# A change to a kernel

A Trainium2 kernel in raw Bass. Each change is traced through the code before it is run; then its result is given, and at the end why.

## The inputs

From the reference program:

~~~python
kernel_name = 'mk_macaron_d2_jaxref_r8_895da4'
~~~

The reference program's inputs, by name, type and shape:

~~~text
L0_attn_x: float32 [8, 256, 128]
L0_attn_qkv_w: float32 [384, 128]
L0_attn_qkv_b: float32 [384]
L0_attn_out_w: float32 [128, 128]
L0_attn_out_b: float32 [128]
L0_attn_decay_alpha: float32 [16]
L0_ffn_wqkv: float32 [2, 128, 1536]
L0_ffn_q_scale: float32 [2, 64]
L0_ffn_k_scale: float32 [2, 64]
L0_ffn_wo: float32 [2, 512, 128]
L0_ffn_ln_g: float32 [2, 128]
L0_ffn_ln_b: float32 [2, 128]
L0_ffn_w1: float32 [2, 128, 682]
L0_ffn_b1: float32 [2, 682]
L0_ffn_w2: float32 [2, 341, 128]
L0_ffn_b2: float32 [2, 128]
L1_attn_w_qkv: float32 [128, 384]
L1_attn_b_qkv: float32 [384]
L1_attn_w_gate: float32 [128, 128]
L1_attn_b_gate: float32 [128]
L1_attn_w_proj: float32 [128, 128]
L1_attn_b_proj: float32 [128]
L1_attn_ln_g: float32 [128]
L1_attn_ln_b: float32 [128]
L1_ffn_Ws1: float32 [128, 512]
L1_ffn_bs1: float32 [512]
L1_ffn_Ws2: float32 [256, 128]
L1_ffn_bs2: float32 [128]
L1_ffn_We1: float32 [12, 128, 768]
L1_ffn_be1: float32 [12, 768]
L1_ffn_We2: float32 [12, 384, 128]
L1_ffn_be2: float32 [12, 128]
L1_ffn_Wr: float32 [128, 12]
L1_ffn_br: float32 [12]
~~~

## The kernel

This version passes the check below. Parts that the changes do not touch are left out, as marked.

~~~python
from collections import namedtuple
from contextlib import ExitStack
import concourse.bass as bass
import itertools
import numpy as np
from concourse import mybir
F32 = mybir.dt.float32
U32 = mybir.dt.uint32
F16 = mybir.dt.float16
BF16 = mybir.dt.bfloat16
ALU = mybir.AluOpType
ACT = mybir.ActivationFunctionType
AX_X = mybir.AxisListType.X
P = 128
D = 128
NBATCH, SEQ = 8, 256
NT = NBATCH * SEQ // P
CH = 512
NCH = NT * P // CH
CT = CH // P
DEPTH, LH, LD, WIN = 2, 8, 64, 64
INNER = LH * LD
HID = int(D * 4 * 2 / 3)
HCH = [(0, 128), (128, 128), (256, HID - 256)]
QK_SCALE = 8.0
AH, AD, ABLK = 16, 8, 32
E, HS, HR, TAU = 12, 2 * D, 3 * D, 1.5
NEG = -1e25
LN_EPS, DEN_EPS = 1e-5, 1e-6
ARENA = 25002
NXT = (2 * NT * P) // P + E
NU = (2 * NT * P - P) // P + E
def quarter(q):
    return (NU - q + 3) // 4
V_BE1, V_BS1, V_B1, V_LG, V_LB, V_QKVB, V_LQKVB, V_LGATE, V_LNG, V_LNB, V_N = (
    0, 72, 76, 88, 90, 92, 95, 98, 99, 100, 101)
SEMS = """
inv_b stored inv_ps st_y2 st_y3 ld_x zeroed wt_ready ld_first ld_pe ld_late ld_w vec_ps ph_pe ph_act ph_dve
ph_pool x_new stats_raw stats_ready p_self rs_ready ln_done ln_ps q_ps k_ps v_ps vx1 sqk_done rq_ab rk_ab
qr_ready kadd_ready vx0 ssk_raw ss_ready rn_ready kr_ready qT_ps qT_ready kT_ps kT_ready v_ready sim_ready
mx_ready smax_ready exp_done rden_ready probs_ready pT_ps pT_ready pv_done o_ready y_ps x1_done m_stats m_raw
# ... lines 42 to 48 stand in the diff
Semaphores = namedtuple("Semaphores", SEMS)
def rotary_tables():
    f = np.float32
    half = np.arange(0, LD, 2, dtype=f)
    inv = f(1.0) / np.power(f(10000.0), half / f(LD)).astype(f)
    t = np.arange(SEQ, dtype=f)
    fr = (t[:, None] * inv[None, :]).astype(f)
    fr = np.concatenate([fr, fr], -1)
    base = ((half + f(0.4 * LD)) / f(1.4 * LD)).astype(f)
    power = ((t - SEQ // 2) / f(WIN // 2)).astype(f)
    sc = np.power(base[None, :].astype(f), power[:, None]).astype(f)
    sc = np.concatenate([sc, sc], -1)
    sign = np.concatenate([-np.ones(LD // 2, f), np.ones(LD // 2, f)])
    cos, sin = np.cos(fr).astype(f), np.sin(fr).astype(f) * sign
    tabs = np.stack([QK_SCALE * cos * sc, QK_SCALE * sin * sc, cos / sc, sin / sc]).astype(f)
    return np.ascontiguousarray(tabs.reshape(4, 2, P, LD).transpose(2, 0, 1, 3))
def constants():
    i, j = np.arange(P)[:, None], np.arange(P)[None, :]
    f = np.float32
    band0 = np.where((j <= i) & (i - j <= WIN), 0, NEG).astype(f)
    key1 = np.where(i < WIN, np.where(j < WIN, P + j, j), P + j)
    band1 = np.where((key1 <= i + P) & (i + P - key1 <= WIN), 0, NEG).astype(f)
    part = np.arange(P)
    g, r1, u = part // 32, part // 8 % 4, part % 8
    acon = np.zeros((P, 12 + 4 * AH), f)
    atab = np.zeros((P, 2, 4, SEQ), f)
    pos = np.arange(SEQ)
    blk, loc = pos // ABLK, pos % ABLK - ABLK // 2
    for r in range(4):
        acon[:, r] = r1 == r
        acon[:, 4 + r] = r1 == (r + 1) % 4
        acon[:, 8 + r] = r1 == (r + 2) % 4
        acon[part, 12 + r * AH + 4 * g + r] = 1
        for b in range(SEQ // ABLK):
            side = np.sign(blk - b)
            atab[(r1 == (r + 1) % 4) & (u == b), 0, r] = -(ABLK * abs(blk - b) + side * loc) * (side != 0)
            atab[(r1 == (r + 1) % 4) & (u == b), 1, r] = blk == b
            atab[(r1 == (r + 2) % 4) & (u == b), 0, r] = blk == b
            atab[(r1 == (r + 2) % 4) & (u == b), 1, r] = np.sign(b - blk) * loc
        atab[(r1 == (r + 3) % 4) & (u == 0), 1, r] = -1
    tri = (i <= j).astype(f)
# ... lines 90 to 104 left out
def build(nc, a, out):
    with ExitStack() as ctx:
# ... lines 107 to 123 left out
        vec = sb("vec", [P, V_N])
        mhalf = sb("mhalf", [P, NT])
        ebase = sb("ebase", [P, NT])
        qs_row = sb("qs_row", [P, DEPTH, LD])
        ks_row = sb("ks_row", [P, DEPTH, LD])
        b2_row = sb("b2_row", [P, DEPTH, D])
# ... lines 130 to 146 left out
        arena = sb("arena", [P, ARENA])
        def cut(start, *shape):
            n = int(np.prod(shape))
            assert start + n <= ARENA
            v = arena[:, start:start + n]
            names = "abcd"[:len(shape)]
            if len(shape) > 1:
                sizes = dict(zip(names[1:], shape[1:]))
                v = v.rearrange(f"p ({' '.join(names)}) -> p {' '.join(names)}", **sizes)
            return v
        wqkv = cut(18432, DEPTH, 3 * INNER)
        wo = cut(21504, DEPTH, 4, D)
        w1 = cut(22528, 2 * HID)
        w2 = cut(23210, DEPTH, 3, D)
        rtab = cut(23978, DEPTH, 4, 2, LD)
# ... lines 162 to 166 left out
        kT = [cut(n * 1024, 4, SEQ) for n in range(2)]
        qT = [cut(2048 + n * 1024, 4, SEQ) for n in range(2)]
        vv = [cut(4096 + n * 1024, 2, INNER) for n in range(2)]
        vx = [cut(6144 + n * 512, INNER) for n in range(2)]
        rab = cut(7168, 4, INNER)
        sq = cut(9216, 2, INNER)
        qr = cut(10240, INNER)
        kadd = cut(10752, INNER)
        kr = cut(11264, INNER)
# ... lines 176 to 181 left out
        sm = [sb(f"sm{n}", [P, 2, SEQ]) for n in range(2)]
# ... lines 183 to 193 left out
        gl = sb("gl", [P, 3, CH])
        act_b = sb("act_b", [P, 3, CH])
# ... lines 196 to 198 left out
        vs = cut(0, NT, AH, 32)
        qTa, kTa = cut(8192, NT * P), cut(10240, NT * P)
        qs, ks = cut(12288, 2, 4, SEQ), cut(14336, 2, 4, SEQ)
        atab = cut(16384, 2, 4, SEQ)
        apick = sb("apick", [P, 4, AH])
        acoef = sb("acoef", [P, 3, 4])
        aon = [x1b[:, :], xs[:, :]]
        aoT = [hn[:, :], hT2[:, :]]
        def flat(t):
            return t[:, :, :].rearrange("p a b -> p (a b)")
        gl_flat, act_flat = flat(gl), flat(act_b)
        mpad = act_flat[:, 0:1024].rearrange("p (r t c) -> p r t c", r=4, t=2)
        oraw = [v[:, 1024:1312].rearrange("p (r t g d) -> p r t g d", r=4, t=2, g=4)
                for v in (gl_flat, act_flat)]
        oT_flat = flat(oT)
        aos = [oT_flat[:, n * SEQ:(n + 1) * SEQ] for n in range(2)]
        arec = ss[:, :, :].rearrange("p a (b g) -> p (a b) g", g=4).rearrange("p (r t) g -> p r t g", t=2)
        def alphaD(h):
            return gl_flat[:, h * ABLK:(h + 1) * ABLK]
        def aP(n, g):
            k = 4 * (n % 2) + g
            return flat((sm[0], sm[1], pA[0], pA[1], pB[0], pB[1])[k]) if k < 6 else pT[k - 6][:, :]
        def halves(t):
            return [t[:, n * NT * E:(n + 1) * NT * E].rearrange("p (t e) -> p t e", e=E) for n in range(2)]
        oh = halves(flat(pA[0]))
        both, lg = halves(flat(pA[1]))
        tot, pre0 = halves(flat(pB[0]))
        pre1, place = halves(flat(pB[1]))
        prod, wtmp = halves(pT[0])
        need = pT[1][:, 0:E * NT].rearrange("p (e t) -> p e t", e=E)
        top = sb("top", [P, NT, 8])
        idx = sb("idx", [P, NT, 8], U32)
        idf = sb("idf", [P, NT, 2])
        rw = sb("rw", [P, NT, 4])
        wc = sb("wc", [P, 2, NT])
        wT = sb("wT", [P, CH])
        iota16 = sb("iota16", [P, NXT + P], F16)
        ntile = sb("ntile", [P, E])
        etile = sb("etile", [P, 2, E])
        ecmp = sb("ecmp", [P, NXT, E])
        tef = sb("tef", [P, 2, NXT])
        te = sb("te", [P, NXT], U32)
        posf = sb("posf", [P, 2, NT])
        pos = sb("pos", [P, 2, 2, NT], U32)
        posh = sb("posh", [P, 2, 2, NT])
        code = sb("code_sb", [P, 2, NT])
# ... lines 245 to 258 stand in the diff
        z0, z1 = flat(pB[0]), flat(pB[1])
        z2, noT = pT[0][:, :], pT[1][:, :]
        osb = sm[0][:, :, :].rearrange("p a (b d) -> p (a b) d", d=P)
        vA = [cut(E * 5 * HR, CT, D + 1), act_flat[:, 0:CT * (D + 1)].rearrange("p (t d) -> p t d", d=D + 1)]
        am = [flat(sm[1])[:, 0:384], cut(E * 5 * HR + 516, 384)]
        ndr = sb("ndr", [P, 2, CT])
        u_rows = nc.dram_tensor("u_rows", [NT * P, D], F32, kind="Internal").ap()
        y_rows = nc.dram_tensor("y_rows", [2 * NT * P + NXT * P, D], F32, kind="Internal").ap()
        block = ctx.enter_context(nc.Block())
        engines = ("pe", "act", "dve", "pool")
        done = {"pe": s.ph_pe, "act": s.ph_act, "dve": s.ph_dve, "pool": s.ph_pool}
        def phase_end(eng, me, k):
            eng.drain().then_inc(done[me], 1)
            for other in engines:
                if other != me:
                    eng.wait_ge(done[other], k)
            eng.sem_inc(s.passed, 1)
        def wait_apart(eng, sem, count):
            eng.wait_ge(sem, count)
            eng.sem_inc(s.passed, 1)
        def bc(ap, shape):
            return ap.broadcast_to(shape)
        def heads(ap):
            return ap.rearrange("p (h d) -> p h d", h=LH)
        def flipped(ap):
            return ap.rearrange("p (h a d) -> p h a d", h=LH, a=2)[:, :, ::-1, :]
        N_ZEROED = 3
        N_FIRST, N_PE, N_VEC, N_LATE = 4, 2, 26, 31
        def setup_sync(sp):
            def row(ap, n):
                return ap.rearrange("(o n) -> o n", o=1).broadcast_to([P, n])
            x_rows = a["L0_attn_x"].rearrange("b (t p) d -> p (b t) d", p=P)
            def x_chunk(c, sem):
                ts = slice(c * CT, (c + 1) * CT)
                sp.dma_start(X[:, ts, :], x_rows[:, ts, :]).then_inc(sem, 16)
            qkv = a["L0_ffn_wqkv"].rearrange("l k n -> k l n")
            x_chunk(0, s.ld_x)
            sp.dma_start(ident[:, :], a["ident"]).then_inc(s.ld_pe, 16)
            sp.dma_start(wqkv[:, 0, :], qkv[:, 0, :]).then_inc(s.ld_pe, 16)
            for c in range(1, NCH):
                x_chunk(c, s.ld_xr)
            first = [(rot[:, :, :, :], a["rot"])]
            for t, src in ((ks_row, a["L0_ffn_k_scale"]), (qs_row, a["L0_ffn_q_scale"])):
                first.append((t[:, :, :], src.rearrange("(o l) d -> o l d", o=1).broadcast_to([P, DEPTH, LD])))
# ... lines 303 to 309 left out
            vec_loads = [(vec_rows[V_BE1:V_BE1 + 72, :], a["L1_ffn_be1"].rearrange("e (c k) -> (e c) k", k=P)),
                         (vec_rows[V_BS1:V_BS1 + 4, :], a["L1_ffn_bs1"].rearrange("(c k) -> c k", k=P)),
# ... lines 312 to 317 left out
            for l in range(DEPTH):
# ... lines 319 to 330 left out
            late = [(b2_row[:, :, :], a["L0_ffn_b2"].rearrange("(o l) d -> o l d", o=1).broadcast_to([P, DEPTH, D])),
# ... lines 332 to 363 left out
        TABLES = {"k0": 1, "q0": 2, "casts": 3, "vec": 4, "l1": 5, "aw": 6}
# ... lines 365 to 380 left out
        def vec_out(dve):
            dve.wait_ge(s.vec_ps, 1)
            dve.tensor_copy(vec[:, :], BO[:, 0:V_N]).then_inc(s.wt_ready, 1)
            dve.wait_ge(s.wt_ready, TABLES["vec"])
            dve.tensor_scalar(vec[:, V_QKVB:V_QKVB + 1], vec[:, V_QKVB:V_QKVB + 1], AD ** -0.5, None, ALU.mult)
# ... lines 386 to 420 left out
        def xe_out(act, n, c, bank):
            w = NT * P // XE[n]
            act.wait_ge(s.ln_ps, XE_N[n] + c + 1)
            turned_out(act, uT[:, c * w:(c + 1) * w], bank[:, 0:w], True).then_inc(s.uT_ready, 1)
# ... lines 425 to 444 left out
        def lo_pe(pe, l, pb):
# ... lines 446 to 517 left out
            def pv(q):
# ... lines 519 to 524 left out
                if not n:
                    pe.wait_ge(s.wt_ready, TABLES["vec"])
                if n == 2 * NT:
                    pe.wait_ge(s.uT_ready, NCH + NBATCH)
# ... lines 529 to 642 left out
        def lo_act(act, l, pb):
# ... lines 644 to 670 left out
            def exps(q, x):
# ... lines 672 to 677 left out
                for u in range(4):
                    m = act.activation(pr[:, u * P:(u + 1) * P], BS[x][:, u * P:(u + 1) * P], ACT.Exp,
                                       bias=nb8[:, par, x, u:u + 1], scale=rn[:, q % 4, 0, 2 * u + x:2 * u + x + 1],
# ... lines 681 to 754 left out
        H = cut(14336, NT, D)
# ... lines 756 to 759 left out
        def ff_pe(pe, l, pb):
# ... lines 761 to 770 left out
            def up(b):
                pe.wait_ge(s.hT2_ready, hb + b + 1)
                for c, (h0, n) in enumerate(HCH):
                    if b:
                        pe.wait_ge(s.act_ready, 3 * (hb + b - 1) + c + 1)
                    elif c == 0:
                        pe.wait_ge(s.exp_done, 2 * (pb + 1) * NT)
                        pe.wait_ge(s.ld_w, 16 * (pb + 1))
# ... lines 779 to 826 left out
        def ff_dve(dve, l, pb, coef):
# ... lines 828 to 850 left out
            def act(b, c):
# ... lines 852 to 856 left out
                dve.scalar_tensor_tensor(act_of(b, c, n), MG[c][0:n, 0:SEQ], vec[0:n, r:r + 1], gl_of(b, c, n),
# ... lines 858 to 894 left out
        def ff_act(act, l, pb):
            hb = pb * NBATCH
            def gelu(b):
                for c, (h0, n) in enumerate(HCH):
                    act.wait_ge(s.up_ps, 3 * (hb + b) + c + 1)
                    r = l * 6 + V_B1 + 3 + c
                    act.activation(gl_of(b, c, n), MG[c][0:n, SEQ:2 * SEQ], ACT.Gelu, bias=vec[0:n, r:r + 1])\
                        .then_inc(s.gelu_done, 1)
            def h_out(b):
                act.wait_ge(s.hnT_ps, hb + b + 1)
                act.activation(hT2[:, :], MT[:, 0:SEQ], ACT.Identity, bias=vec[:, l + V_LB:l + V_LB + 1],
                               scale=vec[:, l + V_LG:l + V_LG + 1]).then_inc(s.hT2_ready, 1)
# ... lines 907 to 917 left out
        def ff_pool(pool, l, pb):
# ... lines 919 to 927 left out
            def bias(b):
# ... lines 929 to 934 left out
            def step(j):
                if 0 <= j + 2 < NBATCH:
                    h_power(j + 2)
                if 0 <= j < NBATCH:
                    bias(j)
# ... lines 940 to 942 left out
        def site_pe(pe, site, ph):
            lo0, ff0 = lo_pe(pe, 0, 2 * site), ff_pe(pe, 0, 2 * site)
            lo1, ff1 = lo_pe(pe, 1, 2 * site + 1), ff_pe(pe, 1, 2 * site + 1)
            if not site:
                pe.wait_ge(s.ld_pe, 16 * N_PE)
                xe_turned(pe, 0, 0, BO)
                pe.wait_ge(s.uT_ready, 1)
# ... lines 950 to 956 left out
                pe.wait_ge(s.uT_ready, 2)
# ... lines 958 to 960 left out
                pe.wait_ge(s.uT_ready, NCH)
# ... lines 962 to 1090 left out
        def site_act(act, site, ph):
# ... lines 1092 to 1155 left out
            if not site:
                act.wait_ge(s.alpha_ready, 2)
                act.activation(alpha_w[:, 2, :], alpha_w[:, 1, :], ACT.Ln, bias=1.0).then_inc(s.alpha_ready, 1)
# ... lines 1159 to 1196 left out
        def site_sync(sp, site):
            for l in range(DEPTH):
                pb = l + site * DEPTH
                if pb:
                    sp.wait_ge(s.up_ps, 3 * NBATCH * pb)
                sp.dma_start(w1[:, :], a["L0_ffn_w1"][l, :, :]).then_inc(s.ld_w, 16)
# ... lines 1203 to 1227 left out
        def ap_pe(pe, ph):
# ... lines 1229 to 1233 left out
            for c in range(NCH):
# ... lines 1235 to 1238 left out
                for k, bank in enumerate((bq, bk)):
                    m = pe.matmul(bank[:, :], awT[:, k, :], uT[:, c * CH:(c + 1) * CH], start=True, stop=True)
# ... lines 1241 to 1247 left out
        def ap_act(act, ph):
            act.preload_act_table(ACT.Exp)
            for c in range(NCH):
                cs = slice(c * CH, (c + 1) * CH)
                act.wait_ge(s.aq_ps, c + 1)
                act.activation(qTa[:, cs], B[4 * (c % 2)][:, :], ACT.Identity, bias=vec[:, V_QKVB:V_QKVB + 1],
                               scale=AD ** -0.5)
                act.activation(kTa[:, cs], B[4 * (c % 2) + 1][:, :], ACT.Identity,
                               bias=vec[:, V_QKVB + 1:V_QKVB + 2]).then_inc(s.aq_ready, 1)
            phase_end(act, "act", ph)
        def ap_dve(dve, ph):
# ... lines 1259 to 1262 left out
            dve.tensor_tensor(gl_flat[:, 0:AH * ABLK].rearrange("p (h d) -> p h d", h=AH),
# ... lines 1264 to 1299 left out
        def aa_pe(pe):
            def diagonal(banks, r, sem):
                for x in range(4):
                    for g in range(4):
                        m = pe.matmul(bass.AP(tensor=banks[g], offset=32 * x * 512 + 32 * x,
# ... lines 1305 to 1309 left out
            def sim(n):
# ... lines 1311 to 1322 left out
                if r == 1 and b > 2:
                    pe.wait_ge(s.uT_ready, NCH + b - 2)
# ... lines 1325 to 1476 left out
                if b > 1:
                    act.wait_ge(s.a_yps, b - 1)
                act.activation(aoT[b % 2], AS[2][:, 0:SEQ], ACT.Copy).then_inc(s.a_oTs, 1)
            def step(n):
                if n < NA:
                    exps(n, 0)
                if 0 <= n - 1 < NA:
                    pv_out(n - 1)
                if 0 <= n - 2 < NA:
                    o_out(n - 2)
                if n % 4 == 2 and n > 4:
                    o_turned_out(n // 4 - 1)
                if n % 4 == 3 and n > 8:
                    xe_out(act, 1, n // 4 - 2, AS[2])
                if n < NA:
                    exps(n, 1)
            return Aa(step)
        def strips(pool, b):
            cols = slice(b * SEQ, (b + 1) * SEQ)
            mask = bc(acon[:, 0:4].unsqueeze(2), [P, 4, SEQ])
            for k, (dst, src) in enumerate(((qs, qTa), (ks, kTa))):
                strip = dst[:, b % 2, :, :]
                pool.tensor_tensor(strip, bc(src[:, cols].unsqueeze(1), [P, 4, SEQ]), mask, ALU.mult)\
                    .then_inc(s.a_strip, 1)
                pool.wait_ge(s.a_strip, 4 * b + 2 * k + 1)
                pool.tensor_tensor(strip, strip, atab[:, k, :, :], ALU.add).then_inc(s.a_strip, 1)
        def ap_pool(pool, ph):
            pool.wait_ge(s.alpha_ready, 8)
            pool.wait_ge(s.aq_ready, 1)
            strips(pool, 0)
            phase_end(pool, "pool", ph)
        def aa_pool(pool):
            assert COEF[2] == 1.0
            pool.tensor_tensor(X[:, :, :], X[:, :, :], bc(ob_row[:, :].unsqueeze(1), [P, NT, D]), ALU.add)
            for b in range(1, NBATCH + 2):
                if b < NBATCH:
                    if b > 1:
                        pool.wait_ge(s.a_simT, SIMS * 4 * (b - 1))
                    strips(pool, b)
                if b > 2:
# ... lines 1517 to 1528 stand in the diff
        def sh_up(g):
            return B[1 + 2 * g], B[2 + 2 * g]
        XIN, XY, SH_OUT = B[0], (B[6], B[7]), B[5]
        XG_BANK, XA_BANK = (B[2], B[4]), (B[1], B[3])
        W_BANK = B[7]
        XGELU = [gl_flat[:, n * HR:(n + 1) * HR] for n in range(2)]
        XACT = [act_flat[:, n * HR:(n + 1) * HR] for n in range(4)]
        SH_AT = {2: 0, 5: 1}
        SH_ACT_AT = {5: 2, 8: 3}
        SH_LAST = (2, 3)
        OCT = 2
        LAG = 12
        OH_POOL = (3, 6)
        def oh_pool(m):
            return sum(1 for k in range(m) if k % 8 in OH_POOL)
        def r_pools(k0):
            return k0 * (2 + oh_pool(2 * NT))
        def oh_dve(m):
            return m - oh_pool(m)
        LD_X = (s.ld_x0, s.ld_x1, s.ld_x2, s.ld_x3, s.ld_x4, s.ld_x5, s.ld_x6, s.ld_x7)
        def x_loads(k0, buf):
            return k0 * (NU // XG + (buf < NU % XG))
        def expert(eng, n):
            return eng.value_load(te[0:1, n:n + 1], min_val=0, max_val=E - 1)
        def mx_pe(pe, k0):
            kc, base = k0 * NCH, k0 * NU
            def up(c, g):
                if c:
                    pe.wait_ge(s.s_a, 2 * (kc + c - 1) + g + 1)
                for half in range(2):
                    m = pe.matmul(sh_up(g)[half][:, :], ws1[:, (2 * half + g) * P:(2 * half + g + 1) * P],
                                  uT[:, c * CH:(c + 1) * CH], start=True, stop=True)
                m.then_inc(s.s_up, 1)
            def shared(c):
                pe.wait_ge(s.s_act, 2 * (kc + c) + 2)
                if c:
                    pe.wait_ge(s.s_tmp, kc + c)
                for j in range(CT):
                    js = slice(j * P, (j + 1) * P)
                    for k in range(2):
                        pe.matmul(SH_OUT[:, js], acts[:, c, k, js], ws2[:, k, :], start=(j == 0 and k == 0), stop=False,
                                  skip_group_check=True)
                if not c:
                    pe.wait_ge(s.r_wT, k0 + 1)
                pe.matmul(SH_OUT[:, :], wT[:, c * P:(c + 1) * P], be2[:, :, :].rearrange("p t d -> p (t d)"),
                          start=False, stop=True, skip_group_check=True).then_inc(s.s_dn, 1)
            def weights_turn():
                pe.wait_ge(s.r_w, k0 + 1)
                for c in range(NCH):
                    m = pe.transpose(W_BANK[:, c * P:(c + 1) * P],
                                     wts[:, c * CT:(c + 1) * CT, :].rearrange("p t e -> p (t e)"), ident[:, :])
                m.then_inc(s.r_wps, 1)
            def counts():
                pe.wait_ge(s.r_both, k0 + 1)
                flat_both = both.rearrange("p t e -> p (t e)")
                pe.matmul(RING_CUM[:, 0:NT * E], strict[:, :], flat_both, start=True, stop=True)
                pe.matmul(RING_CUM[:, 256:256 + NT * E], ones[:, :], flat_both, start=True, stop=True)\
                    .then_inc(s.r_cum, 1)
            def ring(m):
                pe.wait_ge(s.inv_b, k0 * oh_dve(2 * NT) + oh_dve(m + 1))
                if oh_pool(m + 1):
                    pe.wait_ge(s.r_pool, r_pools(k0) + 2 + oh_pool(m + 1))
                pe.matmul(RING_INV, ringA[:, m, :], ringB[:, m, :],
                          start=(m == 0), stop=(m == 2 * NT - 1)).then_inc(s.inv_ps, 1)
            def expert(n):
                return pe.value_load(te[0:1, bass.ds(n, 1)], min_val=0, max_val=E - 1)
            def x_turn(i, o, q):
                n, buf = 8 * i + 4 * o + q, 4 * o + q
                pe.wait_ge(LD_X[buf], 16 * (x_loads(k0, buf) + i + 1))
                if not (isinstance(i, int) and n == 0):
                    pe.wait_ge(s.x_T, base + n)
# ... lines 1600 to 1606 stand in the diff
                else:
                    pe.wait_ge(s.x_act, 3 * (base + n - 1))
                for half, bank in ((1, XG_BANK), (0, XA_BANK)):
                    for j in range(3):
                        m = pe.matmul(bank[q % 2][:, j * P:(j + 1) * P],
                                      we1[q][:, half * HR + j * P:half * HR + (j + 1) * P], xT[:, q, :],
                                      start=True, stop=True)
                    m.then_inc(s.x_up, 1)
            def x_down(i, o, q):
                n = 8 * i + 4 * o + q
                e = expert(n)
                pe.wait_ge(s.x_act, 3 * (base + n + 1))
                if isinstance(i, int) and n == 1:
                    pe.wait_ge(s.r_wT, k0 + 1)
                elif not (isinstance(i, int) and n == 0):
                    pe.wait_ge(s.x_y, base + n - 1)
                for j in range(3):
                    m = pe.matmul(XY[q % 2][:, 0:D], XACT[q][:, j * P:(j + 1) * P],
                                  we2[:, bass.ds(e * HR + j * D, D)], start=(j == 0), stop=(j == 2))
                m.then_inc(s.x_dn, 1)
            def group(i, o):
                for q in range(4):
                    n = 8 * i + 4 * o + q
                    if not (isinstance(i, int) and n >= NU):
                        x_up(i, o, q)
                    if q > 1:
                        x_down(i, o, q - 2)
                    elif o:
                        x_down(i, 0, q + 2)
                    elif not (isinstance(i, int) and i == 0):
                        x_down(i - 1, 1, q + 2)
                    if not (isinstance(i, int) and n + 2 >= NU):
                        k = 4 * o + q + 2
                        x_turn(i + k // 8, k % 8 // 4, k % 4)
                    if isinstance(i, int) and n in SH_AT:
                        shared(SH_AT[n])
            up(0, 0)
            up(0, 1)
            counts()
            for c in range(1, NCH):
                up(c, 0)
# ... lines 1648 to 1654 stand in the diff
            x_turn(0, 0, 1)
            weights_turn()
            for i in range(OCT):
                group(i, 0)
                group(i, 1)
            with pe.Fori(OCT, NU // 8) as i:
                group(i, 0)
                group(i, 1)
            group(NU // 8, 0)
            x_down(NU // 8, 0, 2)
            for c in SH_LAST:
                shared(c)
        def mx_act(act, k0):
            kc, base = k0 * NCH, k0 * NU
# ... lines 1669 to 1675 stand in the diff
                if n > 3:
                    act.wait_ge(s.x_up, 2 * (base + n - 3))
                act.activation(xT[:, n % 4, :], XIN[:, 0:P], ACT.Copy).then_inc(s.x_T, 1)
            def gelu(n, e):
                if n > 1:
                    act.wait_ge(s.x_act, 3 * (base + n - 1))
                act.wait_ge(s.x_up, 2 * (base + n) + 1)
                for j in range(3):
                    js = slice(j * P, (j + 1) * P)
                    act.activation(XGELU[n % 2][:, js], XG_BANK[n % 2][:, js], ACT.Gelu,
                                   bias=vec[:, bass.ds(e * 6 + (3 + j), 1)]).then_inc(s.x_gl, 1)
            def y_out(n):
                act.wait_ge(s.x_dn, base + n + 1)
                if n + k0 * NU > 3:
                    act.wait_ge((s.st_y0, s.st_y1, s.st_y2, s.st_y3)[n % 4], 16 * (quarter(n % 4) * k0 + n // 4))
                act.activation(yb[:, n % 4, :], XY[n % 2][:, 0:D], ACT.Copy).then_inc(s.x_y, 1)
            act.preload_act_table(ACT.Gelu)
            for c in range(NCH):
                for g in range(2):
                    hidden(c, g)
            act.wait_ge(s.r_pool, r_pools(k0) + 2)
            x_out(0)
            x_out(1)
            act.wait_ge(s.r_wps, k0 + 1)
            act.activation(wT[:, :], W_BANK[:, :], ACT.Copy).then_inc(s.r_wT, 1)
            for n in range(NU + 2):
                if n < NU:
                    gelu(n, expert(act, n))
                if n > 1:
                    y_out(n - 2)
                if n + 2 < NU:
                    x_out(n + 2)
        R_PLACES = 29
        R_STEPS = 43
        R_TILES = 22
        def mx_dve(dve, k0, coef):
            kc, base = k0 * NCH, k0 * NU
            taken = [k0 * R_STEPS]
            def done_(m):
                m.then_inc(s.r_self, 1)
# ... lines 1716 to 1732 left out
            def softmax():
                dve.wait_ge(s.r_pool, r_pools(k0) + 1)
# ... lines 1735 to 1743 left out
                dve.tensor_tensor(wts[:, :, 0:E], wts[:, :, 0:E], wtmp, ALU.add).then_inc(s.r_w, 1)
# ... lines 1745 to 1801 left out
            for m in range(2 * NT):
                n, t = m // NT, m % NT
                if t % 8 == 0:
                    dve.tensor_tensor(ringB[:, m:m + 8, :], bc(iota16[:, 0:NXT].unsqueeze(1), [P, 8, NXT]),
                                      bc(posh[:, 0, n, t:t + 8].unsqueeze(2), [P, 8, NXT]), ALU.is_equal)
                if m % 8 in OH_POOL:
                    continue
                dve.tensor_scalar(ringA[:, m, :], iota16[:, NXT:NXT + P], posh[:, 1, n, t:t + 1], code[:, n, t:t + 1],
                                  ALU.is_equal, ALU.mult).then_inc(s.inv_b, 1)
            dve.wait_ge(s.inv_ps, (k0 + 1) * 2 * NT)
            done_(dve.tensor_copy(inv[:, 0, :], RING_INV))
            own()
            done_(dve.scalar_tensor_tensor(inv[:, 1, :], inv[:, 0, :], -1.0, inv[:, 0, :], ALU.mult, ALU.max))
            done_(dve.tensor_scalar(inv[:, 2, :], inv[:, 0, :], 0.0, None, ALU.is_equal))
            done_(dve.tensor_scalar(inv[:, 4, :], inv[:, 0, :], 0.0, float(NT * P), ALU.is_lt, ALU.mult))
            own()
            done_(dve.tensor_scalar(inv[:, 3, :], inv[:, 1, :], -1.0, 0.0, ALU.add, ALU.max))
            own()
            dve.tensor_copy(inv_u[:, 0, :], inv[:, 3, :]).then_inc(s.r_tab, 1)
            softmax()
            done_(dve.tensor_tensor(inv[:, 2, :], inv[:, 2, :], slot[:, :], ALU.mult))
            done_(dve.tensor_tensor(inv[:, 4, :], inv[:, 4, :], inv[:, 3, :], ALU.add))
            own()
            done_(dve.tensor_tensor(inv[:, 4, :], inv[:, 4, :], inv[:, 2, :], ALU.add))
            own()
            dve.tensor_copy(inv_u[:, 1, :], inv[:, 4, :]).then_inc(s.r_tab, 1)
            for n in range(2):
                m = dve.tensor_scalar(wc[:, n, :], rw[:, :, 2 + n], coef, None, ALU.mult)
            done_(m)
            own()
            assert taken[0] == (k0 + 1) * R_STEPS, taken
            def act_in(n, e):
                if n > 3:
                    dve.wait_ge(s.x_dn, base + n - 3)
                dve.wait_ge(s.x_up, 2 * (base + n) + 2)
                for j in range(3):
                    js = slice(j * P, (j + 1) * P)
                    dve.wait_ge(s.x_gl, 3 * (base + n) + j + 1)
                    dve.scalar_tensor_tensor(XACT[n % 4][:, js], XA_BANK[n % 2][:, js], vec[:, bass.ds(e * 6 + j, 1)],
                                             XGELU[n % 2][:, js], ALU.add, ALU.mult).then_inc(s.x_act, 1)
# ... lines 1842 to 1858 stand in the diff
                    shared_act(SH_ACT_AT[n])
            for c in SH_LAST:
                shared_in(c)
        BACK = ((0, 1, 2, 3), (0, 1, 2, 3))
        def sums(k0, c):
            return 2 * NT + c * (CT + 1) if k0 else 2 * c * CT
        def wait_added(eng, k0, c):
            eng.wait_ge(s.x_sum, sums(k0, c) + (CT + 1 if k0 else 2 * CT))
        def gathered(n, c):
            return (U[:, :, :], uT[:, :].rearrange("p (t d) -> p t d", d=D))[n][:, c * CT:(c + 1) * CT, :]
        def add_experts(dve, k0, c):
            dve.wait_ge((s.gat0, s.gat1, s.gat2, s.gat3)[c], 16 * 2 * (k0 + 1))
            dve.wait_ge(s.s_tmp, NCH * (k0 + 1))
            for n in range(2):
                for t in range(c * CT, (c + 1) * CT):
                    if n:
                        dve.wait_ge(s.x_sum, sums(k0, c) + t - c * CT + 1)
                    dve.scalar_tensor_tensor(X[:, t, :], gathered(n, c)[:, t - c * CT, :], wc[:, n, t:t + 1], X[:, t, :],
                                             ALU.mult, ALU.add).then_inc(s.x_sum, 1)
        def scale_second(act, c):
            act.wait_ge((s.gat0, s.gat1, s.gat2, s.gat3)[c], 16 * 4)
            for t in range(CT):
                g = gathered(1, c)[:, t, :]
                m = act.activation(g, g, ACT.Identity, scale=wc[:, 1, c * CT + t:c * CT + t + 1])
            m.then_inc(s.x_scaled, 1)
        def add_last(dve, c):
            xc = X[:, c * CT:(c + 1) * CT, :]
            dve.wait_ge((s.gat0, s.gat1, s.gat2, s.gat3)[c], 16 * 4)
            dve.wait_ge(s.s_tmp, NCH * 2)
            for t in range(CT):
                dve.scalar_tensor_tensor(xc[:, t, :], gathered(0, c)[:, t, :], wc[:, 0, c * CT + t:c * CT + t + 1],
                                         xc[:, t, :], ALU.mult, ALU.add).then_inc(s.x_sum, 1)
            dve.wait_ge(s.x_scaled, c + 1)
            dve.wait_ge(s.x_sum, sums(1, c) + CT)
            dve.tensor_tensor(xc, xc, gathered(1, c), ALU.add).then_inc(s.x_sum, 1)
        def mx_pool(pool, k0):
            kc, base = k0 * NCH, k0 * NU
            def gather(n):
                if n >= XG:
                    pool.wait_ge(s.x_ps, base + n - XG + 1)
                pool.indirect_dma_start(xg[:, n % XG, :], None, u_rows[:, :],
                                        bass.IndirectOffsetOnAxis(ap=inv_u[:, 0, n:n + 1], axis=0))\
                    .then_inc(LD_X[n % XG], 16)
            def scatter(n):
                pool.wait_ge(s.x_y, base + n + 1)
                pool.indirect_dma_start(y_rows[:, :], bass.IndirectOffsetOnAxis(ap=inv_u[:, 1, n:n + 1], axis=0),
                                        yb[:, n % 4, :], None)\
                    .then_inc((s.st_y0, s.st_y1, s.st_y2, s.st_y3)[n % 4], 16)
            pool.wait_ge(s.r_m12, k0 + 1)
            pool.tensor_tensor(rw[:, :, 1], ebase[:, :], rw[:, :, 0], ALU.pow).then_inc(s.r_pool, 1)
            pool.wait_ge(s.r_self, k0 * R_STEPS + R_TILES)
            pool.tensor_scalar(tef[:, 1, :], tef[:, 0, :], float(E - 1), 0.0, ALU.min, ALU.add).then_inc(s.p_self, 1)
            pool.wait_ge(s.p_self, next(p_own))
            pool.tensor_copy(te[:, :], tef[:, 1, :]).then_inc(s.r_pool, 1)
            pool.wait_ge(s.r_self, k0 * R_STEPS + R_PLACES)
            for m in range(2 * NT):
                if m % 8 in OH_POOL:
                    n, t = m // NT, m % NT
                    pool.tensor_scalar(ringA[:, m, :], iota16[:, NXT:NXT + P], posh[:, 1, n, t:t + 1],
                                       code[:, n, t:t + 1], ALU.is_equal, ALU.mult).then_inc(s.r_pool, 1)
            pool.wait_ge(s.r_tab, 2 * k0 + 1)
            pool.wait_ge(s.stored, 16 * (k0 + 1))
            for n in range(NU + LAG):
                if n < NU:
                    gather(n)
                if n == LAG:
                    pool.wait_ge(s.r_tab, 2 * k0 + 2)
                if n >= LAG:
                    scatter(n - LAG)
        N_EW = 3
        def mx_sync(sp, k0):
            base = k0 * NU
            if not k0:
                sp.wait_ge(s.x1_done, 4 * NT)
                sp.wait_ge(s.ld_w, 16 * 2 * DEPTH)
                for n in range(N_EW):
# ... lines 1935 to 1949 stand in the diff
                for n in range(2):
                    dst = (U[:, :, :], uT[:, :].rearrange("p (t d) -> p t d", d=D))[n][:, c * CT:(c + 1) * CT, :]
                    r0 = (n * NT + c * CT) * P
                    sp.dma_start(dst, y_rows[r0:r0 + CT * P, :].rearrange("(t p) d -> p t d", p=P))\
                        .then_inc((s.gat0, s.gat1, s.gat2, s.gat3)[c], 16)
        LA_SUM = LA_T = NCH + NBATCH
        LA_RS = LA_LN = NCH + 3 * NBATCH
        LA_X = 3 * NBATCH
        LB_T, LB_G, LB_Q, LB_K, LB_V, LB_A, LB_N, LB_X = (B[4], B[5]), (B[2], B[3]), B[0], B[1], B[3], (B[4], B[5]), (B[6], B[7]), B[2]
        def la_chunk(v, c):
            return v[:, c * CH:(c + 1) * CH]
        def la_pe(pe, ph):
            def turned(c):
                pe.wait_ge(s.ln_done, LA_LN + c + 1)
                if c > 1:
                    pe.wait_ge(s.uT_ready, LA_T + c - 1)
                for j in range(CT):
                    m = pe.transpose(LB_T[c % 2][:, j * P:(j + 1) * P], U[:, c * CT + j, :], ident[:, :])
                m.then_inc(s.ln_ps, 1)
            def gate_proj(c):
                pe.wait_ge(s.uT_ready, LA_T + c + 1)
                if c > 1:
                    pe.wait_ge(s.n_gate, c - 1)
                pe.matmul(LB_G[c % 2][:, :], ngate[:, :], la_chunk(uT, c), start=True, stop=True).then_inc(s.n_gps, 1)
            def k_proj(c):
                if c:
                    pe.wait_ge(s.n_k, c)
                pe.matmul(LB_K[:, :], nqkv[:, D:2 * D], la_chunk(uT, c), start=True, stop=True).then_inc(s.n_kps, 1)
            def q_proj(c):
                if c:
                    pe.wait_ge(s.n_qf, c)
                pe.matmul(LB_Q[:, :], nqkv[:, 0:D], la_chunk(uT, c), start=True, stop=True).then_inc(s.n_qps, 1)
            def v_proj(c):
                if c:
                    pe.wait_ge(s.n_v, c)
                else:
                    pe.wait_ge(s.n_gate, NCH)
                for j in range(CT):
                    t = c * CT + j
                    m = pe.matmul(LB_V[:, j * P:(j + 1) * P], uT[:, t * P:(t + 1) * P], nqkv[:, 2 * D:3 * D],
# ... lines 1990 to 2025 left out
            def x_turned(c):
                pe.wait_ge(s.ln_done, LA_LN + NCH + c + 1)
                if c:
                    pe.wait_ge(s.uT_ready, LA_T + NCH + c)
# ... lines 2030 to 2032 left out
            def logits(c):
                pe.wait_ge(s.uT_ready, LA_T + NCH + c + 1)
# ... lines 2035 to 2072 left out
        def la_act(act, ph):
            def normed(c):
                act.wait_ge(s.ln_ps, LA_T + c + 1)
                act.activation(la_chunk(uT, c), LB_T[c % 2][:, :], ACT.Identity, bias=vec[:, V_LNB:V_LNB + 1],
                               scale=vec[:, V_LNG:V_LNG + 1]).then_inc(s.uT_ready, 1)
            def gates(c):
                act.wait_ge(s.n_gps, c + 1)
                act.activation(la_chunk(gate, c), LB_G[c % 2][:, :], ACT.Sigmoid, bias=vec[:, V_LGATE:V_LGATE + 1])\
                    .then_inc(s.n_gate, 1)
            def exps(c):
# ... lines 2083 to 2088 left out
                act.activation(z0[:, :], LB_Q[:, :], ACT.Relu, bias=labias[:, 1:2], scale=-1.0).then_inc(s.n_neg, 1)
# ... lines 2090 to 2104 left out
            def x_out(c):
                act.wait_ge(s.ln_ps, LA_T + NCH + c + 1)
                act.activation(la_chunk(uT, c), LB_X[:, :], ACT.Copy).then_inc(s.uT_ready, 1)
# ... lines 2108 to 2124 left out
        def la_dve(dve, ph):
            bq, bk = (vec[:, V_LQKVB + k:V_LQKVB + k + 1] for k in range(2))
# ... lines 2127 to 2144 left out
            def gated(c):
# ... lines 2146 to 2149 left out
                dve.scalar_tensor_tensor(kf[c % 2][:, :], LB_K[:, :], bk, la_chunk(gate, c), ALU.add, ALU.mult)\
# ... lines 2151 to 2296 left out
_INS = ["L0_attn_x", "L0_attn_qkv_w", "L0_attn_qkv_b", "L0_attn_out_w", "L0_attn_out_b", "L0_attn_decay_alpha",
# ... lines 2298 to 2300 left out
        "L1_ffn_bs2", "L1_ffn_We1", "L1_ffn_be1", "L1_ffn_We2", "L1_ffn_be2", "L1_ffn_Wr", "L1_ffn_br"]
# ... lines 2302 to 2316 left out
~~~

## The check

Each version is built for the chip and then run in the instruction-level simulator with its race detector on. The run must end, and the outputs must be finite and agree with the reference within bounds. A version can fail by a data race, a semaphore race, a deadlock, NaN or inf, wrong values, a read of memory that it has not written, or a refusal by the build. The simulator fills memory that was never written with NaN and refuses most reads of bytes that still belong to an earlier tile.

## Change 1, to the kernel above

~~~diff
--- before.py
+++ after.py
@@ -42,7 +42,7 @@
 m_rs hn_ready hnT_ps hT2_ready up_ps gelu_done act_ready dn_ps x1b_ready x2_ready xT_ps xT_done aq_ps av_ps
 aq_ready av_ready a_strip a_sim a_mx a_mT a_add a_simT a_exp a_pv a_pvs a_oT a_oraw a_norm a_nT a_oTs a_yps
 alpha_ready r_lg r_self r_m12 r_pool r_both r_cum r_wps r_wT s_up s_act s_dn s_tmp ld_x0 ld_x1 st_y0 st_y1
-x_ps x_T x_gl x_act x_dn x_y gat0 gat1 x_sum passed ld_x2 ld_x3 ld_e0 ld_e1 ld_e2 ld_e3 r_w s_a uT_ready x_up
+x_ps x_T x_gl x_act x_dn x_y gat0 gat1 x_sum passed ld_x2 ld_x3 x_w r_w s_a uT_ready x_up
 r_tab h_ld n_gps n_gate n_kps n_k n_neg n_exp n_kf n_qps n_qf n_vps n_v n_att n_am n_num n_den n_rec n_o
 n_oT_ps n_oT n_yps gat2 gat3 ld_xr ld_x4 ld_x5 ld_x6 ld_x7 p_sum x_scaled
 """.split()
@@ -245,14 +245,14 @@
         slot = sb("slot_sb", [P, NXT])
         inv = sb("inv", [P, 5, NXT])
         inv_u = sb("inv_u", [P, 2, NXT], U32)
-        ringA = arena[:, 7168:7168 + NT * P].bitcast(F16).rearrange("p (r c) -> p r c", r=2 * NT)
+        ringA = arena[:, 18608:18608 + NT * P].bitcast(F16).rearrange("p (r c) -> p r c", r=2 * NT)
         ringB = arena[:, 17920:17920 + NT * NXT].bitcast(F16).rearrange("p (r c) -> p r c", r=2 * NT)
         strict = sb("strict_sb", [P, P])
         ones = sb("ones", [P, P])
         br_row = sb("br_row", [P, E])
         yb = stg
         we2 = cut(E * 2 * HR, E * HR)
-        gate = cut(3072, NT * P)
+        gate = cut(E * 3 * HR, NT * P)
         labias = sb("labias", [P, 2])
         qf = [flat(pA[0]), gl_flat[:, 0:CH]]
         kf = [flat(pA[1]), gl_flat[:, CH:2 * CH]]
@@ -1517,12 +1517,14 @@
                     xe_power(pool, 1, b - 3)
         MX_AT = E * 3 * HR
         acts = cut(MX_AT, NCH, 2, CH)
-        sh_a = cut(3072, NCH, 2, CH)
+        sh_a = ((cut(22528, CH), cut(22528 + CH, CH)), (cut(22528 + 2 * CH, CH), cut(22528 + 3 * CH, CH)),
+                (flat(sm[0]), flat(sm[1])), (oT_flat, gl_flat[:, 2 * HR:2 * HR + CH]))
         XG = 8
         xg = cut(MX_AT + 7168, XG, D)
         xT = cut(MX_AT + 7168 + XG * D, 4, P)
         WB = 4
-        we1 = [cut(n * 2 * HR, 2 * HR) for n in range(WB)]
+        we1_all = cut(0, E * 2 * HR)
+        we1 = [cut(17920 + n * 2 * HR, 2 * HR) for n in range(WB)]
         RING_LG = B[0][:, 0:NT * E]
         RING_CUM = B[6]
         RING_INV = B[0][:, 256:256 + NXT]
@@ -1600,7 +1602,7 @@
                 pe.transpose(XIN[:, 0:P], xg[:, buf, :], ident[:, :]).then_inc(s.x_ps, 1)
             def x_up(i, o, q):
                 n = 8 * i + 4 * o + q
-                pe.wait_ge((s.ld_e0, s.ld_e1, s.ld_e2, s.ld_e3)[q], 16 * (quarter(q) * k0 + 2 * i + o + 1))
+                pe.wait_ge(s.x_w, base + n + 1)
                 pe.wait_ge(s.x_T, base + n + 1)
                 if isinstance(i, int) and n < 2:
                     pe.wait_ge(s.s_a, 2 * (kc + NCH))
@@ -1648,7 +1650,7 @@
                 up(c, 1)
             for m in range(2 * NT):
                 ring(m)
-            pe.wait_ge(s.ld_w, 16 * (2 * DEPTH + N_EW))
+            pe.wait_ge(s.ld_w, 16 * (2 * DEPTH + 2 * N_EW))
             pe.wait_ge(s.r_pool, r_pools(k0) + 2)
             pe.wait_ge(s.r_tab, 2 * k0 + 1)
             x_turn(0, 0, 0)
@@ -1669,7 +1671,7 @@
             def hidden(c, g):
                 act.wait_ge(s.s_up, 2 * (kc + c) + g + 1)
                 act.activation(acts[:, c, g, :], sh_up(g)[1][:, :], ACT.Gelu, bias=vec[:, V_BS1 + 2 + g:V_BS1 + 3 + g])
-                act.activation(sh_a[:, c, g, :], sh_up(g)[0][:, :], ACT.Identity, bias=vec[:, V_BS1 + g:V_BS1 + g + 1])\
+                act.activation(sh_a[c][g], sh_up(g)[0][:, :], ACT.Identity, bias=vec[:, V_BS1 + g:V_BS1 + g + 1])\
                     .then_inc(s.s_a, 1)
             def x_out(n):
                 act.wait_ge(s.x_ps, base + n + 1)
@@ -1842,17 +1844,30 @@
             def shared_act(c):
                 for g in range(2):
                     dve.wait_ge(s.s_a, 2 * (kc + c) + g + 1)
-                    dve.tensor_tensor(acts[:, c, g, :], acts[:, c, g, :], sh_a[:, c, g, :], ALU.mult).then_inc(s.s_act, 1)
+                    dve.tensor_tensor(acts[:, c, g, :], acts[:, c, g, :], sh_a[c][g], ALU.mult).then_inc(s.s_act, 1)
             def shared_in(c):
                 xc = X[:, c * CT:(c + 1) * CT, :]
                 dve.wait_ge(s.s_dn, kc + c + 1)
                 dve.scalar_tensor_tensor(xc, SH_OUT[:, :].rearrange("p (t d) -> p t d", t=CT), coef, xc,
                                          ALU.mult, ALU.add).then_inc(s.s_tmp, 1)
+            def weights(n, e):
+                if n >= WB:
+                    dve.wait_ge(s.x_up, 2 * (base + n - WB + 1))
+                w = we1_all[:, bass.ds(e * (2 * HR), 2 * HR)]
+                dve.tensor_tensor(we1[n % WB], w, w, ALU.max).then_inc(s.x_w, 1)
             dve.wait_ge(s.r_pool, r_pools(k0) + 2)
-            shared_act(0)
-            shared_act(1)
+            dve.wait_ge(s.ld_w, 16 * (2 * DEPTH + 2 * N_EW))
+            held = {}
+            for n in range(WB - 1):
+                held[n] = expert(dve, n)
+                weights(n, held[n])
+                if n:
+                    shared_act(n - 1)
             for n in range(NU):
-                act_in(n, expert(dve, n))
+                act_in(n, held.pop(n))
+                if n + WB - 1 < NU:
+                    held[n + WB - 1] = expert(dve, n + WB - 1)
+                    weights(n + WB - 1, held[n + WB - 1])
                 if n - 2 in SH_AT:
                     shared_in(SH_AT[n - 2])
                 if n in SH_ACT_AT:
@@ -1935,15 +1950,10 @@
                     e0, e1 = 4 * n, 4 * n + 4
                     sp.dma_start(we2[:, e0 * HR:e1 * HR].rearrange("k (c n) -> k c n", n=D),
                                  a["L1_ffn_We2"][e0:e1].rearrange("e (c k) n -> k (e c) n", k=P)).then_inc(s.ld_w, 16)
+                    sp.dma_start(we1_all[:, e0 * 2 * HR:e1 * 2 * HR].rearrange("k (e n) -> k e n", e=4),
+                                 a["L1_ffn_We1"][e0:e1].rearrange("e k n -> k e n")).then_inc(s.ld_w, 16)
             sp.wait_ge(s.ln_done, (LN_AT[3] + NBATCH, LA_LN + 2 * NCH)[k0])
             sp.dma_start(u_rows.rearrange("(t p) d -> p t d", p=P), U[:, :, :]).then_inc(s.stored, 16)
-            sp.wait_ge(s.r_pool, r_pools(k0) + 2)
-            for n in range(NU):
-                if n >= WB:
-                    sp.wait_ge(s.x_up, 2 * (base + n - WB + 1))
-                e = expert(sp, n)
-                sp.dma_start(we1[n % WB], a["L1_ffn_We1"][bass.ds(e, 1), :, :].rearrange("o k n -> k (o n)"))\
-                    .then_inc((s.ld_e0, s.ld_e1, s.ld_e2, s.ld_e3)[n % WB], 16)
             for q, sem in enumerate((s.st_y0, s.st_y1, s.st_y2, s.st_y3)):
                 sp.wait_ge(sem, 16 * quarter(q) * (k0 + 1))
             for c in BACK[k0]:
~~~

### Trace

1. The hunks in order.
- SEMS: `ld_e0..ld_e3` go, `x_w` comes.
- `ringA` moves from arena word 7168 to 18608. `gate` moves from 3072 to E*3*HR.
- `sh_a` becomes a table of eight pieces in arena 22528.., `sm`, `oT_flat` and `gl_flat`. `we1_all` is new at word 0. The four `we1` buffers move to 17920 + n*768.
- `x_up` on PE waits `x_w` in place of `ld_e*`.
- The PE wait on `ld_w` rises by N_EW.
- `hidden` and `shared_act` index `sh_a[c][g]`.
- DVE gains `weights`, a wait on `ld_w`, and the `held` expert values.
- SP loads all of We1 once, and the per-tile loads with their `r_pool` and `x_up` waits go.

2. Arena map, in 4-byte words. NT = 8*256/128 = 16, E = 12, HR = 384. `we1_all` covers 0..9216, `we2` 9216..13824, `acts` 13824 + 4*2*512 = 17920. `we1` covers 17920..20992. `xg` starts at 13824 + 7168 = 20992 and ends at 22016; `xT` ends at 22528. `sh_a` for chunks 0 and 1 covers 22528..24576, below ARENA = 25002. These regions abut without overlap. The rings lie inside the `we1` region and need their own check.

3. Ring sizes. NXT = (2*16*128)//128 + 12 = 44, and NU = 31 + 12 = 43. `ringB = arena[:, 17920:17920 + NT * NXT]` spans 16*44 = 704 words, 17920..18624. `ringA = arena[:, 18608:18608 + NT * P]` spans 18608..20656. Do they meet? Yes: words 18608..18624 belong to both. The start 18608 equals 17920 + 16*43, the size with NU in place of NXT.

4. Which elements collide. In F16 the shared part is 32 elements per partition. A `ringB` row is 44 F16, or 22 words, so row 31 starts at 17920 + 31*22 = 18602. The overlap is `ringB[:, 31, 12:44]`, which is `ringA[:, 0, 0:32]`.

5. Who touches those bytes. At m = 0 DVE writes `ringB[:, 0:8, :]`, then `ringA[:, 0, :]` with `.then_inc(s.inv_b, 1)`; m = 0 is not in OH_POOL, so this write is DVE's. PE in `ring(0)` waits `s.inv_b` for `oh_dve(1)` = 1 and reads `ringA[:, 0, :]`. At m = 8 and 16 DVE writes rows 8..15 and 16..23 of `ringB`, clear of the overlap. At m = 24, t = 8 satisfies `t % 8 == 0`, and DVE writes `ringB[:, 24:32, :]`, with row 31 landing on `ringA[:, 0, 0:32]`.

6. Is the write at m = 24 held until PE has read? In the loop, m = 0..31, DVE has no wait. Its `dve.wait_ge(s.inv_ps, (k0 + 1) * 2 * NT)` comes after the loop. PE's read is ordered after the first DVE write by `inv_b`, but nothing orders it before the m = 24 write. The Trainium skill states that the engines run in parallel and synchronise only through semaphores. This is an unordered read and write of the same SBUF bytes on every schedule. If PE is late, because `ring(0)` follows its earlier matmuls, the one-hot row for tile 0 also becomes wrong, but the lack of order exists either way.

7. Could the Pool waits in `ring` order it? `oh_pool(1)` = 0, so `ring(0)` has none, and Pool waits cannot hold DVE back. DVE's own two writes to these bytes also have no wait between them. The suspicion stands.

8. Does anything fail earlier? `we1_all` is loaded after `sp.wait_ge(s.x1_done, 4 * NT)` and `ld_w` at 64, the same gate as the printed `we2` load. Words 0..9216 held `kT`, `qT`, `vv`, `vx`, `rab` and, before that, `vs` and part of `qTa`. The x1 outputs of four local blocks depend on the consumers of those buffers; the exact lines of `lo_dve` are left out. No unordered access is shown by the printed lines.

9. `ld_w` count. Each of three trips now issues two DMAs: 3*2 = 6 over 2*DEPTH = 4. The PE and DVE waits are for 16*(4 + 6) = 160, the full total, so the partial-increment hazard of DMA semaphores does not apply to them.

10. `weights` over the rings. `weights(0)` writes 17920..18688 over `ringB` and `ringA`, after DVE has waited for all `inv_ps` increments of the round. All 32 ring matmuls are complete by then, which closes it.

11. The `we1` ring of four. `weights(n)` for n = 4 waits `x_up` >= 2*(base + 1), so tile 0 is consumed before its slot is rewritten. The last, n = 42, waits 2*(base + 39), and tile 38 used slot 2 = 42 % 4. PE waits `x_w` >= base + n + 1, and DVE posts 43 per round. Tile 3's weights follow `act_in(0)`, which needs only tile 0's `x_up` and `x_gl`. No cycle appears: PE tile 2's `shared(0)` needs `s_act` = 2, posted before `act_in(0)`.

12. `tensor_tensor(we1[n % WB], w, w, ALU.max)` reads both inputs from the same SBUF partitions and writes [128, 768] fp32: legal, and max of a value with itself copies it. The register-held offset is e*768 with e at most 11, so it ends at 9216. `held` keeps about four values live, which raises no visible limit.

13. `sh_a` pieces: `gl_flat[:, 768:1280]` lies above `XGELU` (0..768) and below 1536. `sm` pieces are 512 wide, and `oT_flat` holds at least the two 256-wide `aos` slices. The 22528 region replaces `w1`, `w2` and `rtab`, whose site uses precede this phase. `gate` at 13824..15872 shares bytes with `acts`, used in a different stage; the separating lines of `la` are partly left out.

14. Weighing. The `ringA`/`ringB` overlap of 16 words is met in the first router pass, before any expert matmul, and lacks order on every schedule. Wrong values would be its consequence, but the race detector should report the PE read against the DVE write first. The forecast is a data race.

Verdict before the run: it fails with a data race (chance of passing: 3 in 100).

### Result

The version failed with a data race.

~~~text
RaceCondition: Single-core race (core 0)
WRITE(arena) without proper synchronization with prior op READ(arena) which is PE instruction #6080, but this WRITE is only synchronized with PE instructions through #6067.
Prior Instruction I-8594 :  PE Matmult wait:S[inv_b]>=1 out=[dt.float32@bank0_set+256:[[512, 128], [1, 44]]] in=[dt.float16@arena_set+35840:[[50004, 128], [1, 44]], dt.float16@arena_set+37216:[[50004, 128], [1, 128]]] start_tensor_calc=True stop_tensor_calc=False tile_size=(128, 128) tile_position=(0, 0)  update:S[inv_ps]++1
Current Instruction I-21833 : DVE TensorTensor out=[dt.float16@arena_set+36896:[[50004, 128], [1, 352]]] in=[dt.float16@iota16_set:[[172, 128], [0, 8], [1, 44]], dt.float32@posh_set+24:[[64, 128], [1, 8], [0, 44]]] op=AluOpType.is_equal 
~~~

## Trying a fix

Steps 3 to 6 found this. The PE operand at F16 offset 37216 is `ringA[:, 0, :]`, word 18608. The DVE write at 36896 with 352 elements is `ringB[:, 24:32, :]` and ends at 37248, word 18624. `ringA` has to start there, after all NXT columns.

~~~diff
--- before.py
+++ after.py
@@ -246,5 +246,5 @@
         inv = sb("inv", [P, 5, NXT])
         inv_u = sb("inv_u", [P, 2, NXT], U32)
-        ringA = arena[:, 18608:18608 + NT * P].bitcast(F16).rearrange("p (r c) -> p r c", r=2 * NT)
+        ringA = arena[:, 18624:18624 + NT * P].bitcast(F16).rearrange("p (r c) -> p r c", r=2 * NT)
         ringB = arena[:, 17920:17920 + NT * NXT].bitcast(F16).rearrange("p (r c) -> p r c", r=2 * NT)
         strict = sb("strict_sb", [P, P])
~~~

`ringB` ends at word 18624 and `ringA` now spans 18624..20672, below `xg` at 20992, so no byte is shared. Both rings stay inside the `we1` region, whose first write follows the full `inv_ps` count. The remaining risk is a fault that this race hid: a left-out user of words 0..9216, or of the new `sh_a` and `gate` places. The printed counts `x_w` and `ld_w` add up, so a pass is likely. Chance of passing: 85 in 100.

The patched version passed the check.

The run confirms that `ringA` at 18624 clears the race and that no hidden fault shows in the check; the patched version was not run on a chip. The patch cures the fault, adds no wait and gives up nothing of the change. "`ringA` has to start there" is too strong: it may start at any place that is clear of `ringB` and of other live data.

## Why change 1 failed

Nothing orders a PE read before a later DVE write unless DVE waits for an increment that follows the read. The message applies this rule when it finds DVE synchronised with PE only up to an earlier instruction. Before the change `ringA` lay at word 7168, far from `ringB`.

A chip is exposed too: the Trainium skill's overview says engines synchronise only through semaphores and that unsynchronised access to the same memory is a real hazard. If PE is late, it reads an overwritten one-hot row (not run).

The trace in hindsight. Steps 3 to 6 decided it and hold.

Step 12 counts too many when it says `held` "keeps about four values live". The prologue fills three entries; each trip pops one and then adds one, so `held` has at most three.

Step 8, and in step 13 the earlier uses of the 22528 region and `gate`, rested partly on left-out lines. The patched version's pass settles in the simulator the doubts of steps 8 to 13, since it keeps all that code; it says nothing about the chip.

To carry over. When a buffer is moved next to another in a hand-placed arena, recompute the neighbour's end from its own size expression (here `NT * NXT`, not `NT * NU`), then check, for any shared bytes, that each pair of accesses from two engines of which at least one is a write is ordered by a wait, direct or through other engines.
